# Attention state reset moved to the end of each sequence, with the tensor engine's empty-state and unused-update matmuls dropped

A Trainium2 kernel in raw Bass, reviewed for correctness before it was run.

## The reference

~~~python
import numpy as np
import jax
import jax.numpy as jnp
def _softmax(x, axis=-1):
    return jax.nn.softmax(x, axis=axis)
def _gelu(x):
    return jax.nn.gelu(x, approximate=True)
def _silu(x):
    return jax.nn.silu(x)
def _sigmoid(x):
    return jax.nn.sigmoid(x)
def _layernorm(x, axis=-1, eps=1e-05):
    m = jnp.mean(x, axis=axis, keepdims=True)
    v = jnp.var(x, axis=axis, keepdims=True)
    return (x - m) / jnp.sqrt(v + eps)
def _scatter_add(tgt, idx, src, axis=0):
    return tgt.at[idx].add(src)
def _segment_sum(src, seg, n):
    return jax.ops.segment_sum(src, seg, n)
kernel_name = 'mk_prb_d1_jaxref_r8_17d16a'
def setup_inputs(seed: int=0):
    np.random.seed(seed)
    _w = jnp.asarray
    def _L0_attn_setup():
        import jax, jax.numpy as jnp
        import numpy as np
        B, N, H = (2, 512, 256)
        NH, HD = (16, 128)
        BLK = 32
        EPS = 1e-06
        def _lightning_attn(x, slope_rate, w_qkv, w_gate, w_out, norm_w):
            b, n, _ = x.shape
            h, d = (NH, HD)
            nb = n // BLK
            qkv = jax.nn.silu(jnp.einsum('bnf,of->bno', x, w_qkv))
            qkv = qkv.reshape(b, n, h, 3 * d)
            q, k, v = jnp.split(qkv, 3, axis=-1)
            q = q.transpose(0, 2, 1, 3)
            k = k.transpose(0, 2, 1, 3)
            v = v.transpose(0, 2, 1, 3)
            s = slope_rate.astype(jnp.float32)
            arr = jnp.arange(1, BLK + 1, dtype=jnp.float32)
            q_decay = jnp.exp(-s * arr[:, None])
            k_decay = jnp.exp(-s * (BLK - arr)[:, None])
            idx = arr[:, None] - arr[None, :]
            diag_decay = jnp.where(idx >= 0, jnp.exp(-s * idx), 0.0)
            block_decay = jnp.exp(-s * BLK)
            qb = q.reshape(b, h, nb, BLK, d).transpose(2, 0, 1, 3, 4)
            kb = k.reshape(b, h, nb, BLK, d).transpose(2, 0, 1, 3, 4)
            vb = v.reshape(b, h, nb, BLK, d).transpose(2, 0, 1, 3, 4)
            def step(kv, blk):
                qi, ki, vi = blk
                o_inter = jnp.einsum('bhmd,bhde->bhme', qi * q_decay, kv)
                qk = jnp.einsum('bhmd,bhnd->bhmn', qi, ki) * diag_decay
                o_intra = jnp.einsum('bhmn,bhne->bhme', qk, vi)
                kv_new = block_decay * kv + jnp.einsum('bhmd,bhme->bhde', ki * k_decay, vi)
                return (kv_new, o_inter + o_intra)
            kv0 = jnp.zeros((b, h, d, d), dtype=jnp.float32)
            _, out = jax.lax.scan(step, kv0, (qb, kb, vb))
            out = out.transpose(1, 2, 0, 3, 4).reshape(b, h, n, d)
            out = out.transpose(0, 2, 1, 3).reshape(b, n, h * d)
            var = jnp.mean(out * out, axis=-1, keepdims=True)
            out = norm_w * (out * jax.lax.rsqrt(var + EPS))
            gate = jax.nn.sigmoid(jnp.einsum('bnf,of->bno', x, w_gate))
            return jnp.einsum('bno,fo->bnf', gate * out, w_out)
        key = jax.random.key(seed)
        ks = jax.random.split(key, 5)
        scale = 0.02
        x = jax.random.normal(ks[0], (B, N, H), dtype=jnp.float32)
        slopes = (1.0 / 2.0 ** (8.0 * np.arange(1, NH + 1) / NH)).astype(np.float32)
        slope_rate = jnp.asarray(slopes).reshape(NH, 1, 1)
        w_qkv = jax.random.normal(ks[1], (3 * NH * HD, H), dtype=jnp.float32) * scale
        w_gate = jax.random.normal(ks[2], (NH * HD, H), dtype=jnp.float32) * scale
        w_out = jax.random.normal(ks[3], (H, NH * HD), dtype=jnp.float32) * scale
        norm_w = jnp.ones((NH * HD,), dtype=jnp.float32)
        return {'hidden_states': x, 'slope_rate': slope_rate, 'w_qkv': w_qkv, 'w_gate': w_gate, 'w_out': w_out, 'norm_w': norm_w}
    _L0_attn_in = _L0_attn_setup()
    def _L0_ffn_setup():
        import jax, jax.numpy as jnp
        import numpy as np
        B, T, D = (2, 128, 256)
        E, F, K = (64, 64, 4)
        S, HS = (2, 64 * 4)
        key = jax.random.key(seed)
        ks = jax.random.split(key, 9)
        s = 0.02
        f32 = jnp.float32
        return {'x': jax.random.normal(ks[0], (B, T, D), f32), 'router_w': jax.random.normal(ks[1], (D, E), f32) * s, 'router_bias': jnp.zeros((E,), f32), 'wg': jax.random.normal(ks[2], (E, D, F), f32) * s, 'wu': jax.random.normal(ks[3], (E, D, F), f32) * s, 'wd': jax.random.normal(ks[4], (E, F, D), f32) * s, 'swg': jax.random.normal(ks[5], (S, D, HS), f32) * s, 'swu': jax.random.normal(ks[6], (S, D, HS), f32) * s, 'swd': jax.random.normal(ks[7], (S, HS, D), f32) * s}
    _L0_ffn_in = _L0_ffn_setup()
    _d = {'L0_attn_hidden_states': _L0_attn_in['hidden_states'], 'L0_attn_slope_rate': _L0_attn_in['slope_rate'], 'L0_attn_w_qkv': _L0_attn_in['w_qkv'], 'L0_attn_w_gate': _L0_attn_in['w_gate'], 'L0_attn_w_out': _L0_attn_in['w_out'], 'L0_attn_norm_w': _L0_attn_in['norm_w'], 'L0_ffn_router_w': _L0_ffn_in['router_w'], 'L0_ffn_router_bias': _L0_ffn_in['router_bias'], 'L0_ffn_wg': _L0_ffn_in['wg'], 'L0_ffn_wu': _L0_ffn_in['wu'], 'L0_ffn_wd': _L0_ffn_in['wd'], 'L0_ffn_swg': _L0_ffn_in['swg'], 'L0_ffn_swu': _L0_ffn_in['swu'], 'L0_ffn_swd': _L0_ffn_in['swd']}
    _x0 = _d['L0_attn_hidden_states']
    _d['L0_attn_hidden_states'] = jax.random.normal(jax.random.fold_in(jax.random.key(seed), 1), (2, 2048, 256), dtype=_x0.dtype)
    del _x0
    return _d
def reference(L0_attn_hidden_states, L0_attn_slope_rate, L0_attn_w_qkv, L0_attn_w_gate, L0_attn_w_out, L0_attn_norm_w, L0_ffn_router_w, L0_ffn_router_bias, L0_ffn_wg, L0_ffn_wu, L0_ffn_wd, L0_ffn_swg, L0_ffn_swu, L0_ffn_swd):
    def _L0_attn_ref(hidden_states, slope_rate, w_qkv, w_gate, w_out, norm_w):
        import jax, jax.numpy as jnp
        import numpy as np
        B, N, H = (2, 512, 256)
        NH, HD = (16, 128)
        BLK = 32
        EPS = 1e-06
        def _lightning_attn(x, slope_rate, w_qkv, w_gate, w_out, norm_w):
            b, n, _ = x.shape
            h, d = (NH, HD)
            nb = n // BLK
            qkv = jax.nn.silu(jnp.einsum('bnf,of->bno', x, w_qkv))
            qkv = qkv.reshape(b, n, h, 3 * d)
            q, k, v = jnp.split(qkv, 3, axis=-1)
            q = q.transpose(0, 2, 1, 3)
            k = k.transpose(0, 2, 1, 3)
            v = v.transpose(0, 2, 1, 3)
            s = slope_rate.astype(jnp.float32)
            arr = jnp.arange(1, BLK + 1, dtype=jnp.float32)
            q_decay = jnp.exp(-s * arr[:, None])
            k_decay = jnp.exp(-s * (BLK - arr)[:, None])
            idx = arr[:, None] - arr[None, :]
            diag_decay = jnp.where(idx >= 0, jnp.exp(-s * idx), 0.0)
            block_decay = jnp.exp(-s * BLK)
            qb = q.reshape(b, h, nb, BLK, d).transpose(2, 0, 1, 3, 4)
            kb = k.reshape(b, h, nb, BLK, d).transpose(2, 0, 1, 3, 4)
            vb = v.reshape(b, h, nb, BLK, d).transpose(2, 0, 1, 3, 4)
            def step(kv, blk):
                qi, ki, vi = blk
                o_inter = jnp.einsum('bhmd,bhde->bhme', qi * q_decay, kv)
                qk = jnp.einsum('bhmd,bhnd->bhmn', qi, ki) * diag_decay
                o_intra = jnp.einsum('bhmn,bhne->bhme', qk, vi)
                kv_new = block_decay * kv + jnp.einsum('bhmd,bhme->bhde', ki * k_decay, vi)
                return (kv_new, o_inter + o_intra)
            kv0 = jnp.zeros((b, h, d, d), dtype=jnp.float32)
            _, out = jax.lax.scan(step, kv0, (qb, kb, vb))
            out = out.transpose(1, 2, 0, 3, 4).reshape(b, h, n, d)
            out = out.transpose(0, 2, 1, 3).reshape(b, n, h * d)
            var = jnp.mean(out * out, axis=-1, keepdims=True)
            out = norm_w * (out * jax.lax.rsqrt(var + EPS))
            gate = jax.nn.sigmoid(jnp.einsum('bnf,of->bno', x, w_gate))
            return jnp.einsum('bno,fo->bnf', gate * out, w_out)
        return _lightning_attn(hidden_states, slope_rate, w_qkv, w_gate, w_out, norm_w)
    def _L0_ffn_ref(x, router_w, router_bias, wg, wu, wd, swg, swu, swd):
        import jax, jax.numpy as jnp
        import numpy as np
        B, T, D = (2, 128, 256)
        E, F, K = (64, 64, 4)
        S, HS = (2, 64 * 4)
        b, t, d = x.shape
        flat = x.reshape(b * t, d)
        n = flat.shape[0]
        logits = flat @ router_w
        scores = jax.nn.softmax(logits, axis=-1)
        _, topk_idx = jax.lax.top_k(logits + router_bias, K)
        topk_scores = jnp.take_along_axis(scores, topk_idx, axis=-1)
        topk_scores = topk_scores / topk_scores.sum(axis=-1, keepdims=True)
        comb = jnp.zeros((n, E), dtype=flat.dtype).at[jnp.arange(n)[:, None], topk_idx].set(topk_scores)
        g = jax.nn.silu(jnp.einsum('nd,edf->nef', flat, wg))
        u = jnp.einsum('nd,edf->nef', flat, wu)
        routed = jnp.einsum('ne,nef,efd->nd', comb, g * u, wd)
        sg = jax.nn.silu(jnp.einsum('nd,sdh->nsh', flat, swg))
        su = jnp.einsum('nd,sdh->nsh', flat, swu)
        shared = jnp.einsum('nsh,shd->nd', sg * su, swd)
        return (routed + shared).reshape(b, t, d)
    x = L0_attn_hidden_states
    xn = _layernorm(x, axis=-1)
    x = x + _L0_attn_ref(xn, L0_attn_slope_rate, L0_attn_w_qkv, L0_attn_w_gate, L0_attn_w_out, L0_attn_norm_w) + _L0_ffn_ref(xn, L0_ffn_router_w, L0_ffn_router_bias, L0_ffn_wg, L0_ffn_wu, L0_ffn_wd, L0_ffn_swg, L0_ffn_swu, L0_ffn_swd)
    return x
_drawn_inputs = setup_inputs
def setup_inputs(seed=0):
    import zlib
    import numpy as np
    out = dict(_drawn_inputs(seed))
    spreads = {'L0_attn_norm_w': (1.0, 0.6), 'L0_ffn_router_bias': (0.0, 0.8)}
    factors = {'L0_ffn_router_w': 8.0,
     'L0_ffn_wg': 8.0,
     'L0_ffn_wu': 8.0,
     'L0_ffn_wd': 8.0,
     'L0_attn_w_gate': 11.097,
     'L0_ffn_swg': 8.0,
     'L0_ffn_swu': 8.0,
     'L0_ffn_swd': 8.0}
    for name, (base, spread) in spreads.items():
        noise = np.random.default_rng([zlib.crc32(name.encode()), seed]).standard_normal(out[name].shape)
        drawn = base * np.exp(spread * noise) if base else spread * noise
        out[name] = jnp.asarray(drawn.astype(out[name].dtype))
    for name, factor in factors.items():
        out[name] = (out[name] * factor).astype(out[name].dtype)
    return out
~~~

## The kernel before

This version passed the check below.

Parts that the change does not touch are left out, as marked.

~~~python
from contextlib import ExitStack
import concourse.bass as bass
from concourse import mybir
F32 = mybir.dt.float32
F32R = mybir.dt.float32r
BF16 = mybir.dt.bfloat16
I32 = mybir.dt.int32
U32 = mybir.dt.uint32
ALU = mybir.AluOpType
ACT = mybir.ActivationFunctionType
AX = mybir.AxisListType
P = 128
B, N, D = 2, 2048, 256
T = B * N
KD = D // P
NH, HD = 16, 128
SB = 512
NSB = T // SB
CH = SB // P
SB_PER_SEQ = N // SB
NT = T // P
E, F, TOPK = 64, 64, 4
SLOT_TILES = T * TOPK // P + E
S, HS = 2, 256
FT = S * HS // P
LN_EPS = 1e-5
RMS_EPS = 1e-6
NSTEP = NH * NSB
SW = 2 * KD * 512 + FT * D
PLAIN, GATHER = 2, 8
RA, RB = 8, 8
RMS_PARTS = ((0, 8), (8, 28), (28, 32))
RING = 3
assert PLAIN == 2
NPAIR = SLOT_TILES // 2
assert NPAIR == 2 * (GATHER - PLAIN) * NSB and NT == CH * (NH - GATHER)
WE = KD * 2 * F
assert 2 * F == P
SHARED_COLS = (slice(0, 2 * KD * 512), slice(2 * KD * 512, SW))
RMS_BANK = (0, 5, 0)
TURN = ((6, 7), (1, 2))
GU = ((4, 5), (0, 1))
LINKS = 9
WC = KD * 4 * P
TAB = 2 * P + 2
def lightning_moe(nc, x, slope, wqkv, wgate, wout, norm_w, router_w, router_bias,
                  wexp, wdown, swg, swu, swd, out):
    xn_dram = nc.dram_tensor("xn_rows", [T, D], F32, kind="Internal").ap()
    slot_x = nc.dram_tensor("slot_x", [SLOT_TILES * P, D], F32, kind="Internal").ap()
    slot_y = nc.dram_tensor("slot_y", [SLOT_TILES * P, D], F32, kind="Internal").ap()
    tab_dram = nc.dram_tensor("decay_tables", [NH, P, TAB], F32, kind="Internal").ap()
    part = nc.dram_tensor("part", [T, D], F32, kind="Internal").ap()
    part2 = nc.dram_tensor("part2", [T, D], F32, kind="Internal").ap()
    top = ExitStack()
    with top:
        def sem(name):
            return top.enter_context(nc.semaphore(name))
        def sb_in(stack):
            return lambda name, shape, dt=F32: stack.enter_context(nc.sbuf_tensor(name, shape, dt))
        bank = [top.enter_context(nc.psum_tensor(f"bank{i}", [P, 512], F32)) for i in range(8)]
# ... lines 61 to 298 left out
        def at_col(tensor, i):
            return tensor[:, bass.ds(i, 1), :].rearrange("p o n -> p (o n)")
        def chunks(ap):
            return ap.rearrange("p (c m) -> p c m", c=CH)
        def per_chunk(ap):
# ... lines 304 to 317 left out
        def _(sp):
# ... lines 319 to 346 left out
            def load_head(h):
                w = raw[:, 0:WC].rearrange("p (k n) -> p k n", k=KD)
                sp.dma_start(w[:, :, 0:3 * HD], at(wqkv, h)).then_inc(raw_loaded, 16)
                sp.dma_start(w[:, :, 3 * HD:4 * HD], at(wgate, h)).then_inc(raw_loaded, 16)
                sp.dma_start(raw[:, WC:WC + D], at(wout, h)).then_inc(raw_loaded, 16)
                sp.dma_start(raw[:, WC + D:WC + D + 1], at(norm_w, h)).then_inc(raw_loaded, 16)
                sp.dma_start(raw[:, WC + D + 1:], at(tab_dram, h)).then_inc(raw_loaded, 16)
            def next_head(h):
                sp.wait_ge(w_ready, h + 1)
                load_head((h + 1) % NH)
            sp.wait_ge(tab_stored, 16)
            load_head(0)
            for g in range(NSB - 2, NSB):
                group(g)
            def load_rows_to_scatter(first, last):
                with sp.Fori(first, last) as q:
                    for r in range(CH):
# ... lines 364 to 431 left out
        def _(pool):
# ... lines 433 to 449 left out
            def normalise(g):
# ... lines 451 to 455 left out
                for c in range(CH):
                    pool.tensor_scalar(xn[:, c, :], xin[g % RING][:, c, :], mv[:, c, 0:1], rs[:, c:c + 1],
                                       ALU.subtract, ALU.mult).then_inc(xn_ready, 1)
            deviations(0)
            pool.wait_ge(tables, 2)
# ... lines 461 to 470 left out
            def scatter_row(q, r):
# ... lines 472 to 478 left out
                for k in range(TOPK):
                    pool.indirect_dma_start(out=slot_x, out_offset=bass.IndirectOffsetOnAxis(cur_pos[r][:, k:k + 1], 0),
                                            in_=xs[r // 2][:, r % 2, :], in_offset=None).then_inc(scattered[r], 16)
            with pool.Fori(0, NT // CH) as q:
                for r in range(CH):
# ... lines 484 to 486 left out
            with pool.Fori(0, NT // 2) as q:
                for r in range(2):
# ... lines 489 to 496 left out
                    for k in range(TOPK):
                        pool.indirect_dma_start(out=yk[r][:, k, :], out_offset=None, in_=slot_y,
                                                in_offset=bass.IndirectOffsetOnAxis(picked[r][:, k:k + 1], 0)).then_inc(gathered[r], 16)
            for j, (lo, hi) in enumerate(RMS_PARTS):
# ... lines 501 to 503 left out
        def _(act):
# ... lines 505 to 548 left out
            act.wait_ge(dve_const, 5)
            with act.Fori(0, NSB - 1) as g:
                group(g, True)
            def split_high_in(h, par):
# ... lines 553 to 557 left out
            def load_tokens(low, b):
                src = (xh, xl)[low][:, :, bass.ds(b * SB, SB)]
                act.copy(xc[low][:], src).then_inc(xc_ready, 1)
            def step(i, b_next, experts, next_weights=()):
                m = 2 * (i - PLAIN * NSB)
                def turned(r):
# ... lines 564 to 568 left out
                def result(r):
# ... lines 570 to 573 left out
                    ins.then_inc(ys_ready, 1)
                if experts:
                    turned(0)
                act.wait_ge(k_mm, i + 1)
                act.activation(kv[:, 0:2, :].rearrange("p c n -> p (c n)"), bank[0][:], ACT.Silu).then_inc(k_silu, 1)
                act.wait_ge(v_mm, i + 1)
                act.activation(kv[:, 2:4, :].rearrange("p c n -> p (c n)"), bank[1][:], ACT.Silu).then_inc(v_silu, 1)
                if experts:
                    silu_pair(0)
                act.wait_ge(q_mm, i + 1)
                act.activation(qT[:], bank[2][:], ACT.Silu).then_inc(q_silu, 1)
                act.wait_ge(kT_mm, i + 1)
                act.copy(kT[:], bank[3][:]).then_inc(kT_ready, 1)
                if experts:
                    result(0)
                act.wait_ge(v_mm, i + 1)
                load_tokens(0, b_next)
                if experts:
                    turned(1)
                act.wait_ge(g_mm, i + 1)
                act.wait_ge(og_ready, i)
                act.activation(tg[:], bank[0][:], ACT.Tanh, scale=0.5).then_inc(tanh_done, 1)
                if experts:
                    silu_pair(1)
                load_tokens(1, b_next)
                if experts:
                    result(1)
                if next_weights:
                    first_phase_stored(act)
                    split_high_in(*next_weights)
                act.wait_ge(o_mm, i + 1)
                act.wait_ge(ssq_added, i)
                act.activation(o2[:], bank[5][:], ACT.Square).then_inc(o2_ready, 1)
                if next_weights:
                    split_high_out(*next_weights)
                act.wait_ge(og_ready, i + 1)
                act.copy(ogh[:], og[:]).then_inc(ogh_ready, 1)
# ... lines 611 to 618 left out
            act.activation(lc[:].rearrange("p t e -> p (t e)"), lc[:].rearrange("p t e -> p (t e)"), ACT.Exp).then_inc(pr_ready, 1)
            def head(experts):
                def run(h, par):
                    step(h * NSB, 1, experts, (h + 1, 1 - par))
                    with act.Fori(1, NSB - 1) as b:
                        step(h * NSB + b, b + 1, experts)
                    step(h * NSB + NSB - 1, 0, experts)
                return run
            for h in range(PLAIN):
                head(False)(h, h % 2)
# ... lines 629 to 633 left out
        def _(dve):
# ... lines 635 to 639 left out
            dve.wait_ge(pool_step, 7)
            dve.tensor_scalar(ns_all[:], slope_b[:], -1.0, None, ALU.mult).then_inc(route, 1)
            dve.tensor_scalar(dm0[:], dm[:], 0.0, None, ALU.max).then_inc(dve_const, 1)
            dve.wait_ge(route, 1)
            dve.tensor_tensor(karg[:], kcol[:], ns_all[:], ALU.mult).then_inc(dve_const, 1)
            NCONST = 1
            def decay_args(cols_, row):
                return dve.tensor_tensor(tab[:, :, cols_], row.unsqueeze(1).to_broadcast([P, NH, P]),
                                         ns_all[:].unsqueeze(2).to_broadcast([P, NH, P]), ALU.mult)
            decay_args(slice(P, 2 * P), mrow[:]).then_inc(dve_const, 1)
            def statistics(g, q, u):
# ... lines 651 to 658 left out
                dve.wait_ge(aggr_done, CH * (g + 1))
                dve.tensor_scalar(ve[:], mv[:, :, 1], LN_EPS, None, ALU.add).then_inc(var_ready, 1)
            def rows_low(g):
                dve.wait_ge(xf_ready, KD * (g + 1))
# ... lines 663 to 673 left out
            for c in range(CH):
                dve.tensor_scalar(xn[:, c, :], xin[0][:, c, :], mv[:, c, 0:1], rs[:, c:c + 1],
                                  ALU.subtract, ALU.mult).then_inc(xn_ready, 1)
            shared_rest(0)
            dve.wait_ge(dve_const, 3)
# ... lines 679 to 683 left out
            def group(g, q, u, more):
# ... lines 685 to 689 left out
                def shared(ft):
                    j = g * FT + ft
                    dve.wait_ge(ssg_ready, j + 1)
                    if ft >= 2:
                        dve.wait_ge(shl_ready, j - 1)
                    dve.tensor_tensor(sh[ft % 2], ssg[ft % 2], bank[GU[ft % 2][1]][:], ALU.mult).then_inc(sh_ready, 1)
                def shared_low(ft):
                    j = g * FT + ft
# ... lines 698 to 702 left out
                dve.tensor_tensor(lc[:, bass.ds(g * CH, CH), :], lg, mx[:].unsqueeze(2).to_broadcast([P, CH, E]), ALU.subtract).then_inc(lc_ready, 1)
                link(dve.tensor_tensor(lgb[:], lg, per_chunk(rbias[:]), ALU.add))
                dve.nop(nofuse=True)
                for c in range(CH):
                    ins = dve.max(m8[:, c, :], lgb[:, c, :])
                    link(ins) if c == CH - 1 else None
                dve.nop(nofuse=True)
                for c in range(CH):
                    ins = dve.max_index(i8[:, c, :], m8[:, c, :], lgb[:, c, :])
                    link(ins) if c == CH - 1 else None
                idx = idxf[:, bass.ds(g * CH * TOPK, CH * TOPK)]
                link(dve.tensor_copy(idx.rearrange("p (c k) -> p c k", c=CH), i8[:, :, 0:TOPK]))
# ... lines 715 to 723 left out
                dve.nop(nofuse=True)
                with nc.allow_low_precision(reason="counts below 256 are exact"):
                    dve.tensor_reduce(mask[:], oh[:].rearrange("p (c k) e -> p c e k", k=TOPK), AX.X, ALU.add).then_inc(mask_ready, 1)
                shared_low(2)
                shared(3)
# ... lines 729 to 732 left out
                prod4 = prod[:].rearrange("p (c k) e -> p c k e", k=TOPK)
                link(dve.tensor_tensor(prod4, oh4, rk.unsqueeze(2).to_broadcast([P, CH, TOPK, E]), ALU.mult))
                dve.nop(nofuse=True)
                link(dve.tensor_reduce(rank[:, bass.ds(g * CH * TOPK, CH * TOPK)], prod[:], AX.X, ALU.add))
                link(dve.tensor_reduce(mgrp[:], mask[:].rearrange("p c e -> p e c"), AX.X, ALU.add))
                dve.tensor_tensor(macc[:], macc[:], mgrp[:], ALU.add).then_inc(macc_ready, 1)
                assert n[0] == LINKS, n
                if more:
                    rows_low(g + 1)
                dve.wait_ge(part_stored, 16 * g)
                for c in range(CH):
                    dve.wait_ge(down_mm, 2 * g + c // 2 + 1)
                    half = (c % 2) * D
                    dve.tensor_tensor(res4[:, c, :], xin[u][:, c, :], bank[6 + c // 2][:, half:half + D],
                                      ALU.add).then_inc(part_ready, 1)
            def scale_out(h):
                dve.wait_ge(raw_loaded, 80 * (h + 1))
                dve.tensor_scalar(wos[:], raw[:, WC:WC + D], raw[:, WC + D:WC + D + 1], 0.5,
                                  ALU.mult, ALU.mult).then_inc(wos_ready, 1)
            def split_low_in(h, par):
                dve.wait_ge(wh_ready, 2 * (h + 1))
                dve.tensor_tensor(wl[par][:, 0:WC], raw[:, 0:WC], wh[par][:, 0:WC].bitcast(F32), ALU.subtract)
            def split_low_out(h, par):
                dve.tensor_tensor(wl[par][:, WC:WC + D], wos[:], wh[par][:, WC:WC + D].bitcast(F32), ALU.subtract)
                dve.tensor_copy(hc[par][:], raw[:, WC + D + 1:]).then_inc(w_ready, 1)
            with dve.Fori(0, NSB // RING) as q:
                for u in range(RING):
                    group(q * RING + u, q, u, True)
# ... lines 761 to 770 left out
            dve.wait_ge(tot_mm, 1)
            dve.tensor_scalar(tot_a[:], bank[3][:, CH * E:CH * E + E], float(P - 1), None, ALU.add).then_inc(counted, 1)
            dve.wait_ge(counted, 1)
            link(dve.tensor_single_scalar(tot_s[:], tot_a[:], P.bit_length() - 1, ALU.logical_shift_right))
            link(dve.tensor_copy(cnt[:], tot_s[:]))
            link(dve.tensor_tensor_scan(incl[:], cnt[:], zero_e[:], 0.0, ALU.add, ALU.add))
            link(dve.tensor_tensor(base[:], incl[:], cnt[:], ALU.subtract))
            link(dve.tensor_scalar(base2[:], base[:], float(P), None, ALU.mult))
            for j in range(2):
                link(dve.tensor_scalar(le[:, j, :], incl[:], tcol[:, j:j + 1], None, ALU.is_le))
            link(dve.tensor_reduce(ecol[:], le[:], AX.X, ALU.add))
            dve.tensor_scalar(ecl[:], ecol[:], float(E - 1), None, ALU.min).then_inc(ecl_ready, 1)
            def side(n, ins):
                ins.then_inc(side_step, 1)
# ... lines 785 to 789 left out
            def choose(n, values):
                side(n + 2, dve.tensor_tensor(prod[:].rearrange("p (c k) e -> p c k e", k=TOPK),
                                              oh[:].rearrange("p (c k) e -> p c k e", k=TOPK), values, ALU.mult))
            def place_first(b):
                one_hot(3 * b, b)
            def place_next(b):
                choose(3 * b, base2[:].unsqueeze(1).unsqueeze(1).to_broadcast([P, CH, TOPK, E]))
            def place_last(b):
                side(3 * b + 3, dve.tensor_reduce(posf[:], prod[:], AX.X, ALU.add))
                dve.nop(nofuse=True)
                dve.tensor_tensor(pos[:, bass.ds(b * CH, CH), :].rearrange("p t k -> p (t k)"), posf[:],
                                  rank[:, bass.ds(b * CH * TOPK, CH * TOPK)], ALU.add).then_inc(pos_ready, 1)
            def weigh_first(b):
                one_hot(3 * NSB + 4 * b, b)
            def weigh_next(b):
                choose(3 * NSB + 4 * b, lc[:, bass.ds(b * CH, CH), :].unsqueeze(2).to_broadcast([P, CH, TOPK, E]))
            def weigh_last(b):
                dve.nop(nofuse=True)
                side(3 * NSB + 4 * b + 3, dve.tensor_reduce(pk[:, bass.ds(b * CH, CH), :].rearrange("p c k -> p (c k)"), prod[:], AX.X, ALU.add))
                dve.nop(nofuse=True)
                side(3 * NSB + 4 * b + 4, dve.tensor_reduce(z[:, bass.ds(b * CH, CH)], lc[:, bass.ds(b * CH, CH), :], AX.X, ALU.add))
            def weights():
                n = 7 * NSB
                side(n + 1, dve.reciprocal(zi[:], z[:]))
                side(n + 2, dve.tensor_tensor(pz[:], pk[:], zi[:].unsqueeze(2).to_broadcast([P, NT, TOPK]), ALU.mult))
                side(n + 3, dve.tensor_reduce(ps4[:], pz[:], AX.X, ALU.add))
                side(n + 4, dve.reciprocal(pi4[:], ps4[:]))
                dve.tensor_tensor(wgt[:], pz[:], pi4[:].unsqueeze(2).to_broadcast([P, NT, TOPK]), ALU.mult).then_inc(wgt_ready, 1)
            def add_out(i, b_prev, start=False):
                if start:
                    first_phase_stored(dve)
                for k in range(KD):
                    dve.wait_ge(out_mm, KD * i + k + 1)
                    dve.wait_ge(acc_added, KD * i + k)
                    a = acc[:, k, bass.ds(b_prev * SB, SB)]
                    if start:
                        dve.tensor_copy(a, bank[3 + k][:]).then_inc(acc_added, 1)
                    else:
                        dve.tensor_tensor(a, a, bank[3 + k][:], ALU.add).then_inc(acc_added, 1)
            def step(i, b, b_prev, par, experts, zero_count=None, beside=(), next_weights=(), next_out=None, start=False):
                m = 2 * (i - PLAIN * NSB)
                dkT = per_chunk(hc[par][:, 0:P])
                qd = per_chunk(hc[par][:, P:2 * P])
                kd, bd = hc[par][:, 2 * P:2 * P + 1], hc[par][:, 2 * P + 1:2 * P + 2]
                def gated(r):
                    dve.wait_ge(sg_ready, m + r + 1)
                    for j in range(2):
                        dve.tensor_tensor(hT[j * F:(j + 1) * F, :], sg[F:2 * F, j * P:(j + 1) * P],
                                          bank[7][F:2 * F, j * P:(j + 1) * P], ALU.mult).then_inc(hT_ready, 1)
                if beside:
                    beside[0](b)
                if zero_count is not None:
                    dve.wait_ge(state_step, 4 * i)
                    dve.memset(state[:, 0, :], 0.0).then_inc(state_zero, 1)
                if experts:
                    gated(0)
                if zero_count is not None:
                    dve.wait_ge(state_zero, zero_count)
                dve.wait_ge(q_silu, i + 1)
                dve.tensor_tensor(chunks(qp[:]), chunks(qT[:]), qd, ALU.mult).then_inc(qp_ready, 1)
                dve.wait_ge(v_silu, i + 1)
                dve.tensor_scalar(chunks(kp[:]), kv[:, :, 0:HD], kd, None, ALU.mult).then_inc(kp_ready, 1)
                if beside:
                    beside[1](b)
                if next_weights:
                    split_low_in(*next_weights)
                if next_out is not None:
                    scale_out(next_out)
                dve.wait_ge(s_mm, i + 1)
                dve.tensor_tensor(chunks(sm[:]), chunks(bank[1][:]), dkT, ALU.mult).then_inc(sm_ready, 1)
                if experts:
                    gated(1)
                dve.wait_ge(kv_mm, i + 1)
                for c in range(CH - 1):
                    dve.wait_ge(state_step, 4 * i + c)
                    dve.scalar_tensor_tensor(state[:, c + 1, :], state[:, c, :], bd, chunks(bank[2][:])[:, c, :],
                                             ALU.mult, ALU.add).then_inc(state_step, 1)
                add_out(i, b_prev, start)
                if beside:
                    beside[2](b)
                if next_weights:
                    split_low_out(*next_weights)
                dve.wait_ge(o_mm, i + 1)
                dve.wait_ge(state_step, 4 * i + CH - 1)
                dve.scalar_tensor_tensor(state[:, 0, :], state[:, CH - 1, :], bd, chunks(bank[2][:])[:, CH - 1, :],
                                         ALU.mult, ALU.add).then_inc(state_step, 1)
                dve.wait_ge(tanh_done, i + 1)
                dve.wait_ge(o2_ready, i + 1)
                dve.scalar_tensor_tensor(og[:], tg[:], 1.0, bank[5][:], ALU.add, ALU.mult).then_inc(og_ready, 1)
                dve.wait_ge(ssq_added, i)
                q = ssq[:, bass.ds(b * SB, SB)]
                if start:
                    dve.tensor_copy(q, o2[:]).then_inc(ssq_added, 1)
                else:
                    dve.tensor_tensor(q, q, o2[:], ALU.add).then_inc(ssq_added, 1)
                dve.wait_ge(ogh_ready, i + 1)
                dve.tensor_tensor(ogl[:], og[:], ogh[:].bitcast(F32), ALU.subtract).then_inc(ogl_ready, 1)
            def combine(t, n, r):
                dve.wait_ge(summed, TOPK * t)
                dve.nop(nofuse=True)
                dve.tensor_copy(cols[:], at_col(wgt, t)).then_inc(cols_ready, 1)
                dve.wait_ge(cols_ready, t + 1)
                dve.wait_ge(xr_loaded[r], 16 * (n + 1))
                dve.wait_ge(gathered[r], 16 * TOPK * (n + 1))
                for k in range(TOPK):
                    dve.wait_ge(summed, TOPK * t + k)
                    dve.scalar_tensor_tensor(xr[r][:], yk[r][:, k, :], cols[:, k:k + 1], xr[r][:],
                                             ALU.mult, ALU.add).then_inc(summed, 1)
            def head(experts, gather, beside=(), start=False):
                def run(h, par):
                    t0 = (h - GATHER) * CH
                    n0 = (h - GATHER) * 2
                    step(h * NSB, 0, NSB - 1, par, experts, 2 * h + 1, beside, (), h + 1, start)
                    for b in range(1, SB_PER_SEQ) if gather else ():
                        combine(t0 + b - 1, n0 + (b - 1) // 2, (b - 1) % 2)
                        step(h * NSB + b, b, b - 1, par, experts)
                    if not gather:
                        with dve.Fori(1, SB_PER_SEQ) as b:
                            step(h * NSB + b, b, b - 1, par, experts, None, beside, (), None, start)
                    b = SB_PER_SEQ
                    if gather:
                        combine(t0 + CH - 1, n0 + 1, 1)
                    step(h * NSB + b, b, b - 1, par, experts, 2 * h + 2, beside, (h + 1, 1 - par), None, start)
                    with dve.Fori(SB_PER_SEQ + 1, NSB) as b:
                        step(h * NSB + b, b, b - 1, par, experts, None, beside, (), None, start)
                return run
            dve.wait_ge(k_mm, 1)
            head(False, False, (place_first, place_next, place_last), True)(0, 0)
            dve.wait_ge(etab_mm, 1)
            dve.tensor_copy(etab[:], bank[6][0:1, 0:2 * P]).then_inc(routed, 1)
            dve.wait_ge(pr_ready, 1)
            head(False, False, (weigh_first, weigh_next, weigh_last))(1, 1)
            weights()
            dve.wait_ge(wgt_ready, 1)
            heads(dve, PLAIN // 2, GATHER // 2, head(True, False))
            heads(dve, GATHER // 2, NH // 2, head(False, True))
            def mean_squares(j):
                lo, hi = RMS_PARTS[j]
                dve.wait_ge(rms_mm, j + 1)
                dve.tensor_scalar(rmsv[:, lo:hi], bank[RMS_BANK[j]][:, lo:hi], 1.0 / (NH * HD), RMS_EPS,
                                  ALU.mult, ALU.add).then_inc(rmsv_ready, 1)
            mean_squares(0)
            mean_squares(1)
            for b in range(NSB):
                if b == 1:
                    add_out(NSTEP, NSB - 1)
                    mean_squares(2)
                dve.wait_ge(accT_mm, b + 1)
                for c in range(CH):
                    t = b * CH + c
                    for j, (lo, hi) in enumerate(RMS_PARTS):
                        if t == lo:
                            dve.wait_ge(rms_ready, j + 1)
                    if t == 0:
                        dve.wait_ge(res_loaded, 16)
                    elif t >= RA and (t - RA) % RB == 0:
                        dve.wait_ge(more_loaded[(t - RA) // RB], 16)
                    o = last_rows(t, 1).rearrange("p o d -> p (o d)")
                    src = bank[TURN[b % 2][c // 2]][:, (c % 2) * D:(c % 2 + 1) * D]
                    dve.scalar_tensor_tensor(o, src, rms[:, t:t + 1], o, ALU.mult, ALU.add).then_inc(final, 1)
        @block.tensor
        def _(pe):
# ... lines 952 to 963 left out
            def group(g, more):
# ... lines 965 to 998 left out
                def down(c, fts):
                    dst = bank[6 + c // 2][:, (c % 2) * D:(c % 2 + 1) * D]
                    for ft in fts:
# ... lines 1002 to 1006 left out
                        mm = pe.matmul(dst, ll, rh, start=False, stop=(ft == FT - 1))
                    return mm
                pe.wait_ge(swl_ready, 2)
                pe.wait_ge(part_ready, CH * g)
# ... lines 1011 to 1016 left out
                for c in range(0, CH, 2):
                    down(c, range(FT - 1, FT))
                    down(c + 1, range(FT)).then_inc(down_mm, 1)
            with pe.Fori(0, NSB - 1) as g:
                group(g, True)
            group(NSB - 1, False)
            pe.wait_ge(macc_ready, NSB + 1)
            pe.matmul(bank[3][:, CH * E:CH * E + E], ones_bf[:], macc[:], start=True, stop=True).then_inc(tot_mm, 1)
            def project(dst, par, which, b):
                for k in range(KD):
# ... lines 1027 to 1031 left out
                    pe.matmul(dst, lh, rl, start=False, stop=False)
                    mm = pe.matmul(dst, ll, rh, start=False, stop=(k == KD - 1))
                return mm
            def project_kv(half, par):
                for c in range(2 * half, 2 * half + 2):
                    dst = bank[half][:, (c % 2) * 2 * HD:(c % 2 + 1) * 2 * HD]
                    for k in range(KD):
                        cols_ = slice((k * 4 + 1) * P, (k * 4 + 3) * P)
                        lh, ll = (xc[i][:, k, c * P:(c + 1) * P] for i in range(2))
                        rh, rl = wh[par][:, cols_], wl[par][:, cols_]
                        pe.matmul(dst, lh, rh, start=(k == 0), stop=False)
                        pe.matmul(dst, lh, rl, start=False, stop=False)
                        mm = pe.matmul(dst, ll, rh, start=False, stop=(k == KD - 1))
                return mm
            def project_out(i, par):
                pe.wait_ge(ogl_ready, i)
                pe.wait_ge(zeroed, 2)
                for f in range(KD):
                    cols_ = slice(WC + f * P, WC + (f + 1) * P)
                    lh, ll = wh[par][:, cols_], wl[par][:, cols_]
                    dst = bank[3 + f][:]
                    pe.matmul(dst, lh, ogh[:], start=True, stop=False)
                    pe.matmul(dst, lh, ogl[:], start=False, stop=False)
                    pe.matmul(dst, ll, ogh[:], start=False, stop=True).then_inc(out_mm, 1)
            def step(i, b, par, par_prev, experts):
                ch = [slice(c * P, (c + 1) * P) for c in range(CH)]
                m = 2 * (i - PLAIN * NSB)
                def turn(r):
                    pe.wait_ge(pair_loaded[r], 40 * m + 80)
                    pe.wait_ge(ys_ready, m + r)
                    for j in range(2):
                        for k in range(KD):
                            o = (j * KD + k) * P
                            mm = pe.transpose(bank[6][:, o:o + P], xs[r][:, j, k * P:(k + 1) * P], ident[:])
                    mm.then_inc(xsT_mm, 1)
                def gate_up(r):
                    pe.wait_ge(xsT_ready, m + r + 1)
                    for j in range(2):
                        for k in range(KD):
                            mm = pe.matmul(bank[7][:, j * P:(j + 1) * P], we[r][:, j, k * P:(k + 1) * P],
                                           xsT[:, j, k, :], start=(k == 0), stop=(k == KD - 1))
                    mm.then_inc(gu_mm, 1)
                def down(r):
                    pe.wait_ge(hT_ready, 2 * (m + r + 1))
                    for j in range(2):
                        ps = slice(j * F, (j + 1) * F)
                        mm = pe.matmul(bank[6 + j][:, 0:D], hT[ps, :], wd[r][ps, :], start=True, stop=True)
                    mm.then_inc(y_mm, 1)
                pe.wait_ge(xc_ready, 2 * i + 2)
                pe.wait_ge(tanh_done, i)
                project_kv(0, par).then_inc(k_mm, 1)
                if experts:
                    turn(0)
                pe.wait_ge(sm_ready, i)
                project_kv(1, par).then_inc(v_mm, 1)
                if experts:
                    gate_up(0)
                pe.wait_ge(state_step, 4 * i)
                project(bank[2][:], par, 0, b).then_inc(q_mm, 1)
                pe.wait_ge(k_silu, i + 1)
                pe.wait_ge(counted, 1)
                pe.wait_ge(acc_added, KD * i)
                for c in range(CH):
                    if c == CH // 2:
                        pe.wait_ge(v_silu, i + 1)
                    mm = pe.transpose(bank[3][:, ch[c]], kv[:, c, 0:HD], ident[:])
                mm.then_inc(kT_mm, 1)
                if experts:
                    down(0)
                project(bank[0][:], par, 3, b).then_inc(g_mm, 1)
                if experts:
                    turn(1)
                pe.wait_ge(q_silu, i + 1)
                pe.wait_ge(kT_ready, i + 1)
                for c in range(CH):
                    mm = pe.matmul(bank[1][:, ch[c]], kT[:, ch[c]], qT[:, ch[c]], start=True, stop=True)
                mm.then_inc(s_mm, 1)
                if experts:
                    gate_up(1)
                pe.wait_ge(kp_ready, i + 1)
                for c in range(CH):
                    mm = pe.matmul(bank[2][:, ch[c]], kp[:, ch[c]], kv[:, c, HD:2 * HD], start=True, stop=True)
                mm.then_inc(kv_mm, 1)
                project_out(i, par_prev)
                if experts:
                    down(1)
                pe.wait_ge(sm_ready, i + 1)
                pe.wait_ge(qp_ready, i + 1)
                pe.wait_ge(og_ready, i)
                for c in range(CH):
                    pe.wait_ge(state_step, 4 * i + c)
                    pe.matmul(bank[5][:, ch[c]], kv[:, c, HD:2 * HD], sm[:, ch[c]], start=True, stop=False)
                    mm = pe.matmul(bank[5][:, ch[c]], state[:, c, :], qp[:, ch[c]], start=False, stop=True)
                mm.then_inc(o_mm, 1)
            def head(experts):
                def run(h, par):
                    pe.wait_ge(w_ready, h + 1)
                    step(h * NSB, 0, par, 1 - par, experts)
                    with pe.Fori(1, NSB) as b:
                        step(h * NSB + b, b, par, par, experts)
                return run
            pe.wait_ge(w_ready, 1)
            step(0, 0, 0, 0, False)
            with pe.Fori(1, NSB) as b:
                step(b, b, 0, 0, False)
            pe.wait_ge(ecl_ready, 1)
            for j in range(2):
                mm = pe.matmul(bank[6][0:1, j * P:(j + 1) * P], ecl[:, j:j + 1], ident[:], start=True, stop=True)
            mm.then_inc(etab_mm, 1)
            for h in range(1, PLAIN):
                head(False)(h, h % 2)
            heads(pe, PLAIN // 2, GATHER // 2, head(True))
            heads(pe, GATHER // 2, NH // 2, head(False))
            def squares(j):
                for t in range(*RMS_PARTS[j]):
                    mm = pe.matmul(bank[RMS_BANK[j]][:, t:t + 1], ssq[:, t * P:(t + 1) * P], ones[:], start=True, stop=True)
                mm.then_inc(rms_mm, 1)
            def turn_back(b):
                if b >= 2:
                    pe.wait_ge(final, CH * (b - 1))
                for c in range(CH):
                    t = b * CH + c
                    for k in range(KD):
                        o = (c % 2) * D + k * P
                        mm = pe.transpose(bank[TURN[b % 2][c // 2]][:, o:o + P], acc[:, k, t * P:(t + 1) * P], ident[:])
                mm.then_inc(accT_mm, 1)
            pe.wait_ge(ssq_added, NSTEP - 1)
            pe.wait_ge(acc_added, KD * NSTEP)
            pe.wait_ge(tanh_done, NSTEP)
# ... lines 1161 to 1164 left out
            pe.wait_ge(sm_ready, NSTEP)
            pe.wait_ge(state_step, 4 * NSTEP)
            turn_back(1)
            project_out(NSTEP, 1)
# ... lines 1169 to 1175 left out
def kernel(**inputs):
    import numpy as np
    import concourse.bacc as bacc
    from concourse.bass_utils import run_bass_kernel_spmd as run
    a = {k: np.asarray(v) for k, v in inputs.items()}
    feats = a["L0_attn_w_qkv"].reshape(NH, 3, HD, KD, P)
    gates = a["L0_attn_w_gate"].reshape(NH, HD, KD, P)
    wg = a["L0_ffn_wg"].reshape(E, KD, P, F)
    wu = a["L0_ffn_wu"].reshape(E, KD, P, F)
    arrays = {
        "x_rows": a["L0_attn_hidden_states"].reshape(T, D),
        "slope_row": a["L0_attn_slope_rate"].reshape(NH),
        "wqkv_in": feats.transpose(0, 4, 3, 1, 2).reshape(NH, P, KD, 3 * HD),
        "wgate_in": gates.transpose(0, 3, 2, 1),
        "wout_in": a["L0_attn_w_out"].reshape(D, NH, HD).transpose(1, 2, 0),
        "norm_in": a["L0_attn_norm_w"].reshape(NH, HD, 1),
        "router_in": a["L0_ffn_router_w"],
        "bias_in": a["L0_ffn_router_bias"],
# ... lines 1194 to 1201 left out
    args = [nc.dram_tensor(k, v.shape, mybir.dt.from_np(v.dtype), kind="ExternalInput").ap() for k, v in arrays.items()]
    args.append(nc.dram_tensor("out_rows", (T, D), F32, kind="ExternalOutput").ap())
    lightning_moe(nc, *args)
    r = run(nc, [arrays], core_ids=[0])
    return r.results[0]["out_rows"].reshape(B, N, D)
~~~

## The change

The running key-value state is zero at the start of each sequence, so the first chunk's product with it adds nothing, and the update after a sequence's last chunk is never used. The tensor engine now skips both matmuls. The vector engine writes zeros in place of the last state update, under the same semaphore increment, and one memset before the first head replaces the memset and wait that opened every sequence. Loops are split so that the first and last block of each four-block sequence are unrolled with the right flags.

~~~diff
--- before.py
+++ after.py
@@ -825,9 +825,9 @@
                     if start:
                         dve.tensor_copy(a, bank[3 + k][:]).then_inc(acc_added, 1)
                     else:
                         dve.tensor_tensor(a, a, bank[3 + k][:], ALU.add).then_inc(acc_added, 1)
-            def step(i, b, b_prev, par, experts, zero_count=None, beside=(), next_weights=(), next_out=None, start=False):
+            def step(i, b, b_prev, par, experts, last=False, beside=(), next_weights=(), next_out=None, start=False):
                 m = 2 * (i - PLAIN * NSB)
                 dkT = per_chunk(hc[par][:, 0:P])
                 qd = per_chunk(hc[par][:, P:2 * P])
                 kd, bd = hc[par][:, 2 * P:2 * P + 1], hc[par][:, 2 * P + 1:2 * P + 2]
@@ -837,15 +837,10 @@
                         dve.tensor_tensor(hT[j * F:(j + 1) * F, :], sg[F:2 * F, j * P:(j + 1) * P],
                                           bank[7][F:2 * F, j * P:(j + 1) * P], ALU.mult).then_inc(hT_ready, 1)
                 if beside:
                     beside[0](b)
-                if zero_count is not None:
-                    dve.wait_ge(state_step, 4 * i)
-                    dve.memset(state[:, 0, :], 0.0).then_inc(state_zero, 1)
                 if experts:
                     gated(0)
-                if zero_count is not None:
-                    dve.wait_ge(state_zero, zero_count)
                 dve.wait_ge(q_silu, i + 1)
                 dve.tensor_tensor(chunks(qp[:]), chunks(qT[:]), qd, ALU.mult).then_inc(qp_ready, 1)
                 dve.wait_ge(v_silu, i + 1)
                 dve.tensor_scalar(chunks(kp[:]), kv[:, :, 0:HD], kd, None, ALU.mult).then_inc(kp_ready, 1)
@@ -870,10 +865,13 @@
                 if next_weights:
                     split_low_out(*next_weights)
                 dve.wait_ge(o_mm, i + 1)
                 dve.wait_ge(state_step, 4 * i + CH - 1)
-                dve.scalar_tensor_tensor(state[:, 0, :], state[:, CH - 1, :], bd, chunks(bank[2][:])[:, CH - 1, :],
-                                         ALU.mult, ALU.add).then_inc(state_step, 1)
+                if last:
+                    dve.memset(state[:, 0, :], 0.0).then_inc(state_step, 1)
+                else:
+                    dve.scalar_tensor_tensor(state[:, 0, :], state[:, CH - 1, :], bd, chunks(bank[2][:])[:, CH - 1, :],
+                                             ALU.mult, ALU.add).then_inc(state_step, 1)
                 dve.wait_ge(tanh_done, i + 1)
                 dve.wait_ge(o2_ready, i + 1)
                 dve.scalar_tensor_tensor(og[:], tg[:], 1.0, bank[5][:], ALU.add, ALU.mult).then_inc(og_ready, 1)
                 dve.wait_ge(ssq_added, i)
@@ -898,23 +896,29 @@
             def head(experts, gather, beside=(), start=False):
                 def run(h, par):
                     t0 = (h - GATHER) * CH
                     n0 = (h - GATHER) * 2
-                    step(h * NSB, 0, NSB - 1, par, experts, 2 * h + 1, beside, (), h + 1, start)
+                    step(h * NSB, 0, NSB - 1, par, experts, False, beside, (), h + 1, start)
                     for b in range(1, SB_PER_SEQ) if gather else ():
                         combine(t0 + b - 1, n0 + (b - 1) // 2, (b - 1) % 2)
-                        step(h * NSB + b, b, b - 1, par, experts)
+                        step(h * NSB + b, b, b - 1, par, experts, b == SB_PER_SEQ - 1)
                     if not gather:
-                        with dve.Fori(1, SB_PER_SEQ) as b:
-                            step(h * NSB + b, b, b - 1, par, experts, None, beside, (), None, start)
+                        with dve.Fori(1, SB_PER_SEQ - 1) as b:
+                            step(h * NSB + b, b, b - 1, par, experts, False, beside, (), None, start)
+                        b = SB_PER_SEQ - 1
+                        step(h * NSB + b, b, b - 1, par, experts, True, beside, (), None, start)
                     b = SB_PER_SEQ
                     if gather:
                         combine(t0 + CH - 1, n0 + 1, 1)
-                    step(h * NSB + b, b, b - 1, par, experts, 2 * h + 2, beside, (h + 1, 1 - par), None, start)
-                    with dve.Fori(SB_PER_SEQ + 1, NSB) as b:
-                        step(h * NSB + b, b, b - 1, par, experts, None, beside, (), None, start)
+                    step(h * NSB + b, b, b - 1, par, experts, False, beside, (h + 1, 1 - par), None, start)
+                    with dve.Fori(SB_PER_SEQ + 1, NSB - 1) as b:
+                        step(h * NSB + b, b, b - 1, par, experts, False, beside, (), None, start)
+                    b = NSB - 1
+                    step(h * NSB + b, b, b - 1, par, experts, True, beside, (), None, start)
                 return run
             dve.wait_ge(k_mm, 1)
+            dve.memset(state[:, 0, :], 0.0).then_inc(state_zero, 1)
+            dve.wait_ge(state_zero, 1)
             head(False, False, (place_first, place_next, place_last), True)(0, 0)
             dve.wait_ge(etab_mm, 1)
             dve.tensor_copy(etab[:], bank[6][0:1, 0:2 * P]).then_inc(routed, 1)
             dve.wait_ge(pr_ready, 1)
@@ -1052,9 +1056,9 @@
                     dst = bank[3 + f][:]
                     pe.matmul(dst, lh, ogh[:], start=True, stop=False)
                     pe.matmul(dst, lh, ogl[:], start=False, stop=False)
                     pe.matmul(dst, ll, ogh[:], start=False, stop=True).then_inc(out_mm, 1)
-            def step(i, b, par, par_prev, experts):
+            def step(i, b, par, par_prev, experts, first=False, last=False):
                 ch = [slice(c * P, (c + 1) * P) for c in range(CH)]
                 m = 2 * (i - PLAIN * NSB)
                 def turn(r):
                     pe.wait_ge(pair_loaded[r], 40 * m + 80)
@@ -1108,9 +1112,9 @@
                 mm.then_inc(s_mm, 1)
                 if experts:
                     gate_up(1)
                 pe.wait_ge(kp_ready, i + 1)
-                for c in range(CH):
+                for c in range(CH - 1 if last else CH):
                     mm = pe.matmul(bank[2][:, ch[c]], kp[:, ch[c]], kv[:, c, HD:2 * HD], start=True, stop=True)
                 mm.then_inc(kv_mm, 1)
                 project_out(i, par_prev)
                 if experts:
@@ -1119,22 +1123,23 @@
                 pe.wait_ge(qp_ready, i + 1)
                 pe.wait_ge(og_ready, i)
                 for c in range(CH):
                     pe.wait_ge(state_step, 4 * i + c)
-                    pe.matmul(bank[5][:, ch[c]], kv[:, c, HD:2 * HD], sm[:, ch[c]], start=True, stop=False)
-                    mm = pe.matmul(bank[5][:, ch[c]], state[:, c, :], qp[:, ch[c]], start=False, stop=True)
+                    empty = first and c == 0
+                    mm = pe.matmul(bank[5][:, ch[c]], kv[:, c, HD:2 * HD], sm[:, ch[c]], start=True, stop=empty)
+                    if not empty:
+                        mm = pe.matmul(bank[5][:, ch[c]], state[:, c, :], qp[:, ch[c]], start=False, stop=True)
                 mm.then_inc(o_mm, 1)
+            def steps(h, par, par_prev, experts):
+                pe.wait_ge(w_ready, h + 1)
+                for b0 in range(0, NSB, SB_PER_SEQ):
+                    step(h * NSB + b0, b0, par, par if b0 else par_prev, experts, first=True)
+                    with pe.Fori(b0 + 1, b0 + SB_PER_SEQ - 1) as b:
+                        step(h * NSB + b, b, par, par, experts)
+                    step(h * NSB + b0 + SB_PER_SEQ - 1, b0 + SB_PER_SEQ - 1, par, par, experts, last=True)
             def head(experts):
-                def run(h, par):
-                    pe.wait_ge(w_ready, h + 1)
-                    step(h * NSB, 0, par, 1 - par, experts)
-                    with pe.Fori(1, NSB) as b:
-                        step(h * NSB + b, b, par, par, experts)
-                return run
-            pe.wait_ge(w_ready, 1)
-            step(0, 0, 0, 0, False)
-            with pe.Fori(1, NSB) as b:
-                step(b, b, 0, 0, False)
+                return lambda h, par: steps(h, par, 1 - par, experts)
+            steps(0, 0, 0, False)
             pe.wait_ge(ecl_ready, 1)
             for j in range(2):
                 mm = pe.matmul(bank[6][0:1, j * P:(j + 1) * P], ecl[:, j:j + 1], ident[:], start=True, stop=True)
             mm.then_inc(etab_mm, 1)
~~~

## The check

The check is the build for the chip, then a run in the instruction-level simulator with its race detector on. The run must end, and the outputs must be finite and agree with the reference within bounds. The ways it can end:

A. it passes
B. a data race: two accesses to the same memory (SBUF, PSUM or DRAM) that nothing orders, a PSUM bank conflict among them
C. a semaphore race: a wait that different increments can meet, or an increment or clear that is not ordered with a wait and can change what the wait sees
D. deadlock or hang: instructions wait on each other for ever, whether the build finds the cycle, the simulator stops, or the run times out
E. NaN or inf turns up in an output or on the way
F. wrong values: finite, but they differ from the reference by more than the check allows
G. a read of memory that was never written or still holds another tile's data, or an access out of bounds
H. the build refuses the kernel: no space, an operand or instruction that the hardware rules do not allow, or a check of the builder such as low-precision accumulation
I. the chip stops the program with an error

## The review, before the run

**Do the two engines agree on which step is last?** `NSB` is 8 and `SB_PER_SEQ` is 4. On the tensor engine `steps` takes `b0` = 0 and 4. It runs b = 0 first, 1–2 in `Fori(1, 3)`, 3 last, then 4 first, 5–6 in `Fori(5, 7)`, 7 last. On the vector engine the plain path runs 0, `Fori(1, 3)`, 3 with `True`, 4, `Fori(5, 7)`, 7 with `True`. The gather path uses `b == SB_PER_SEQ - 1` over 1..3, with a Python integer. Both give last = {3, 7}, and every block runs once per head. The positional arguments match the new signature at each call.

**`state_step` counts.** Each step still adds four: three from the `CH - 1` loop and one from either the memset or the `scalar_tensor_tensor`. Waits for `4 * i`, `4 * i + c` and the final `4 * NSTEP` are therefore still met. Only the vector engine increments it. Before the fourth increment it waits for `4 * i + CH - 1`, so no increment overtakes another. `state_zero` now has one increment and one visible wait, for 1.

**`state[:, 0, :]`.**
- The memset at the end of step i follows `dve.wait_ge(o_mm, i + 1)`, so the tensor engine's reads of that step are complete.
- It also follows `state_step` ≥ 4i+3, so the vector engine's own c = 0 read is complete.
- The next reader is the c = 0 update of step i+1, behind `dve.wait_ge(state_step, 4 * i + c)`.
- The first step of a sequence has no tensor engine read of slot 0. Later steps keep `pe.wait_ge(state_step, 4 * i + c)`.
- The very first read is covered by the new memset and `dve.wait_ge(state_zero, 1)`.

**`bank[2]`.**
- In a last step chunks 0–2 receive products and chunk 3 keeps the old query projection.
- The vector engine reads chunks 0–2 for states 1–3. Its only read of chunk 3 is in the `else` branch, which a last step does not take.
- `kv_mm` is attached to the third matmul, which is then the last.
- The next projection into the bank waits for `state_step` 4(i+1), after every vector read. `turn_back(1)` waits for `4 * NSTEP`.
- The scalar engine's read is ordered by `q_silu`, as before.

**`bank[5]`.** With `empty`, chunk 0 is one matmul with `start=True, stop=True`. The later `start=True` calls clear written bits over the bank but leave data alone (Trainium skill, PSUM page), and chunk 0's group is already closed. `mm` ends on chunk 3's second matmul, so `o_mm` fires after all of them.

**Removed waits.** The old opening wait on `state_step` and the wait on `state_zero` also stood before the write of `qp`. That write is still safe, because the preceding step waited for `o_mm`. The write of `kp` is safe through `kv_mm`. Steps inside the loops never had these two waits.

**Weights and side work.** `par if b0 else par_prev` uses the old parity only for the head's first `project_out`. `steps(0, 0, 0, False)` repeats the old first call. `beside` still runs for b = 0..7 in order, so `side_step` and `pos_ready` counts hold. `next_weights` stays at b = 4 and `next_out` at b = 0.

**Deadlock.** No engine gained a wait on a later event. The initial memset depends only on `k_mm` ≥ 1, which was already waited for there.

**Numerics.** The dropped product was with exact zeros and the dropped update was overwritten, so results are unchanged.

**Least trusted place.** The initial memset now comes before `beside[0]`, that is `place_first`, where it used to follow it. If `state` shared bytes with a first-phase buffer, some ordering might have come from the `one_hot` body, which is not shown. The `k_mm` wait still stands before it. The first head's explicit `first_phase_stored` wait always came later than the memset, so `state` did not rely on it.

Chances: A 92%, B 3%, C 1%, D 1%, E 0.5%, F 1%, G 0.5%, H 1%, I 0%.

Forecast: A.

## The result

The version passed the check.

## An earlier try

An earlier version of this change deadlocked:

~~~text
DeadlockException: Deadlock detected!
simulate(): machine quiescent with 26 timeline(s) still parked — deadlock:
  core 0 I-10301: parked on SemWait { wait: SyncWait { sync_type: semaphore, id: 196, ant_name: Some("y_mm"), wait_mode: sem_ge_reg, wait_value: None, wait_reg: Some("SP_tmp_312") }, receive_overhead_ns: 0 }
  core 0 I-10506: parked on DeviceAcquire { device: Engine { engine: DVE, component: WAIT_STAGE }, role: OTHER, parts: DeviceParts { mask: 65535, mode: 0 } }
  core 0 I-1364: parked on SemWait { wait: SyncWait { sync_type: semaphore, id: 198, ant_name: Some("y_stored0"), wait_mode: sem_ge_imm, wait_value: Some(768), wait_reg: None }, receive_overhead_ns: 8 }
  core 0 I-1753: parked on SemWait { wait: SyncWait { sync_type: semaphore, id: 196, ant_name: Some("y_mm"), wait_mode: sem_ge_reg, wait_value: None, wait_reg: Some("Activation_tmp_1735") }, receive_overhead_ns: 4 }
  core 0 I-3769: parked on SemWait { wait: SyncWait { sync_type: semaphore, id: 159, ant_name: Some("s_mm"), wait_mode: sem_ge_reg, wait_value: None, wait_reg: Some("DVE_tmp_3756") }, receive_overhead_ns: 7 }
[cut]
~~~

From that version to this one:

~~~diff
--- before.py
+++ after.py
@@ -832,18 +832,20 @@
                 qd = per_chunk(hc[par][:, P:2 * P])
                 kd, bd = hc[par][:, 2 * P:2 * P + 1], hc[par][:, 2 * P + 1:2 * P + 2]
                 def gated(r):
                     dve.wait_ge(sg_ready, m + r + 1)
                     for j in range(2):
                         dve.tensor_tensor(hT[j * F:(j + 1) * F, :], sg[F:2 * F, j * P:(j + 1) * P],
                                           bank[7][F:2 * F, j * P:(j + 1) * P], ALU.mult).then_inc(hT_ready, 1)
                 if beside:
                     beside[0](b)
+                if experts:
+                    gated(0)
                 dve.wait_ge(q_silu, i + 1)
                 dve.tensor_tensor(chunks(qp[:]), chunks(qT[:]), qd, ALU.mult).then_inc(qp_ready, 1)
                 dve.wait_ge(v_silu, i + 1)
                 dve.tensor_scalar(chunks(kp[:]), kv[:, :, 0:HD], kd, None, ALU.mult).then_inc(kp_ready, 1)
                 if beside:
                     beside[1](b)
                 if next_weights:
                     split_low_in(*next_weights)
                 if next_out is not None:
~~~

## Which parts matter

Each of these was run through the same check:

- the change without its part at lines 874 to 908 (from `dve.scalar_tensor_tensor(state[:, 0, :], state[:, CH - 1, :], bd, chun`) of the kernel before: passed the check
- the change without its part at lines 1112 to 1136 (from `for c in range(CH):`) of the kernel before: passed the check

## Why

The change moves the zero reset into the vector engine's last step of a sequence and drops two matmuls. Four places carry the risk.

**The count of `state_step`.** Each step must add four. Three come from the `CH - 1` loop. The fourth is either the update or `dve.memset(state[:, 0, :], 0.0).then_inc(state_step, 1)`. The next step's c = 0 update waits `dve.wait_ge(state_step, 4 * i + c)`. Order matters here even on one engine: the Trainium skill's VectorE page says the pipeline drain does not make a same-engine read after write safe. Had the memset kept `state_zero`, the count would stay one short: in the next step the tensor engine would stop at `pe.wait_ge(state_step, 4 * i)`, before the query projection, and the vector engine would stop behind it at its wait for `q_silu` (not run).

**The overwrite of `state[:, 0, :]`.** The memset follows `dve.wait_ge(o_mm, i + 1)`, so the tensor engine has finished reading that step's states. The memset before the first head is followed by `dve.wait_ge(state_zero, 1)`. The run without the part at lines 1112 to 1136 restores every matmul, so the tensor engine again reads slot 0 at each sequence start. It passed, so the vector engine's new order also serves the old readers. For the first step that read is ordered through `qp_ready`.

**The skipped matmuls.** Both engines take blocks 3 and 7 as last. In a last step `kv_mm` sits on the third matmul, and the branch with the memset does not read chunk 3 of `bank[2]`. In a first step chunk 0 of `bank[5]` is one matmul with `start=True`. Skipping that one and keeping the state product, which has `start=False`, would have left the chunk without a start of its own (not run).

**`gated(0)`.** It stood between the two removed `zero_count` blocks, and the earlier try lost it. On the tensor engine, `down(0)` with `pe.wait_ge(hT_ready, 2 * (m + r + 1))` stands before the score matmuls that raise `s_mm`. On the vector engine, `dve.wait_ge(s_mm, i + 1)` stands before `gated(1)`. In the first expert step i = 16, so m = 0 and `down(0)` needs `hT_ready` at 2. Without `gated(0)` the only visible increments come from `gated(1)`. So the tensor engine waits for `hT_ready` and the vector engine waits for `s_mm`. The report fits: "s_mm" is waited on through "DVE_tmp_3756", and "y_mm", raised at the end of `down`, through "SP_tmp_312" and "Activation_tmp_1735". The tensor engine's own line is not among those printed, and the trip is counted from the code. Restoring the two lines is the only difference to the version that passed.

**What the evidence does not settle.** The run without the part at lines 874 to 908 also passed. As read from the diff, that variant clears the state only once. The memset at the end of a sequence is gone, and the old memset at the start belongs to a part that stayed removed. Slot 0 then carries `state[:, CH - 1, :]` times `bd`, plus the query projection left in chunk 3 of `bank[2]`, and the next sequence's state 1 takes `bd` times that. The tensor engine skips slot 0 itself, but not the later states. In that run the check's bounds therefore did not tell a reset state from an unreset one. No error size is printed, so whether the decay or the rest of the output hides it is open. That the delivered version resets correctly rests on reading the code, not on the value comparison.

## On a chip

No chip run is shown. Keeping chunk 0 of `bank[5]` while later `start=True` matmuls clear its written bits rests on the Trainium skill's PSUM page, which gives it as measured on trn2 that only the bits are cleared and the data stay. A comparison on a chip with the same bounds would probably not show a missing reset either, as the passing run without lines 874 to 908 suggests.

## The review in hindsight

The forecast was right. The deciding steps were the trip lists, which gave last = {3, 7} on both engines, and the sentence "Each step still adds four: three from the `CH - 1` loop and one from either the memset or the `scalar_tensor_tensor`." Together with the `o_mm` wait before the memset they close the reset.

One argument was too weak. The review closed deadlock with "No engine gained a wait on a later event." The earlier try gained no such wait either, and it deadlocked because increments of `hT_ready` were lost. The review never counted `hT_ready`, although `gated(0)` sits exactly between the two removed `zero_count` blocks. Two increments from `gated(0)` and two from `gated(1)`, set against `2 * (m + r + 1)`, would have settled that semaphore.

Its statement that results are unchanged holds by reading. The run without lines 874 to 908 shows that a pass alone could not have confirmed it.

## What to carry to other kernels

When blocks are deleted around a surviving statement, count the increments of every semaphore raised in that stretch, not only of those the change is about. A deadlock can come from a lost increment without any new wait. When work is dropped as redundant, check that both engines agree on which trips drop it and that the completion increment sits on the last instruction that remains. A passing comparison may not be sensitive to the state being reset, so trace the reset in the code as well.
